# A change to a kernel

A Trainium2 kernel in raw Bass. Each change is traced through the code before it is run; then its result is given, and at the end why.

## The inputs

The reference program's inputs, by name, type and shape:

~~~text
x: float32 [32, 128, 128]
ctx_1024: float32 [32, 77, 128]
mask_Bx1xSxS2_ff1: float32 [32, 1, 128, 77]
L0_attn_Wq: float32 [128, 128]
L0_attn_Wk: float32 [128, 128]
L0_attn_Wv: float32 [128, 128]
L0_attn_Wo: float32 [128, 128]
L0_attn_gn_weight: float32 [128]
L0_attn_gn_bias: float32 [128]
L0_xattn_wq_w: float32 [128, 128]
L0_xattn_wq_b: float32 [128]
L0_xattn_wk_w: float32 [128, 128]
L0_xattn_wk_b: float32 [128]
L0_xattn_wv_w: float32 [128, 128]
L0_xattn_wv_b: float32 [128]
L0_xattn_wo_w: float32 [128, 128]
L0_xattn_wo_b: float32 [128]
L0_ffn_ln1_g: float32 [128]
L0_ffn_ln1_b: float32 [128]
L0_ffn_attn_w: float32 [128, 128]
L0_ffn_ln2_g: float32 [128]
L0_ffn_ln2_b: float32 [128]
L0_ffn_gate_w: float32 [8, 128]
L0_ffn_gate_proj: float32 [8, 512, 128]
L0_ffn_up_proj: float32 [8, 512, 128]
L0_ffn_down_proj: float32 [8, 128, 512]
L1_attn_W_write: float32 [128, 128]
L1_attn_W_read: float32 [128, 128]
L1_attn_decay: float32 []
L1_attn_log_alpha: float32 []
L1_xattn_Wq: float32 [128, 128]
L1_xattn_Wk: float32 [128, 128]
L1_xattn_Wv: float32 [128, 128]
L1_xattn_Wp: float32 [128, 128]
L1_xattn_bp: float32 [128]
L1_xattn_lq1: float32 [4]
L1_xattn_lk1: float32 [4]
L1_xattn_lq2: float32 [4]
L1_xattn_lk2: float32 [4]
L1_xattn_subln_w: float32 [8]
L1_ffn_Wg: float32 [8, 128]
L1_ffn_W1: float32 [8, 256, 128]
L1_ffn_W2: float32 [8, 128, 256]
L1_ffn_W3: float32 [8, 256, 128]
~~~

## The kernel

This version passes the check below. Parts that the changes do not touch are left out, as marked.

~~~python
import math
from collections import namedtuple
from contextlib import ExitStack
import concourse.bass as bass
import numpy as np
from concourse import mybir
F32 = mybir.dt.float32
F16 = mybir.dt.float16
BF16 = mybir.dt.bfloat16
I32 = mybir.dt.int32
ALU = mybir.AluOpType
ACT = mybir.ActivationFunctionType
AX = mybir.AxisListType
P = 128
EPS = 1e-5
def build(nc, D, out):
    NB, S, C = D["x_tok"].shape[1], D["x_T"].shape[2], D["x_T"].shape[0]
    SK = D["ctx_T"].shape[2]
    GB = 4
    NG = NB // GB
# ... lines 21 to 25 left out
    with ExitStack() as ctx:
        def sb(name, shape, dt=F32, scope=ctx):
            return scope.enter_context(nc.sbuf_tensor(name, shape, dt))
        def signal(name):
            return ctx.enter_context(nc.semaphore(name))
        ps = ctx.enter_context(nc.psum_tensor("ps", [P, 8, 512], F32))
# ... lines 32 to 34 left out
        ctx_T = sb("ctx_T_sb", [P, NB, SK])
# ... lines 36 to 41 left out
        xmask = sb("xmask_sb", [P, 5, P])
# ... lines 43 to 71 left out
        def W(n):
            return proj[:, PJ[n], :]
        def col(n):
            return cols[:, CO[n]:CO[n] + 1]
        def group(G):
            return slice(G * GB, (G + 1) * GB)
# ... lines 78 to 100 left out
        normed = signal("x_normalized")
        LN_AT = {"ret": 0, "x0": NG, "moe": 2 * NG, "fin": 4 * NG, "mem": 5 * NG, "x1": 6 * NG, "choice": 7 * NG}
# ... lines 103 to 116 left out
        def layer_rstd(e, at, G):
            e.wait_ge(N.aggr, at + 1)
            e.tensor_scalar(veps[:, group(G)], mv[:, group(G), 1], EPS, None, ALU.add).then_inc(N.eps, 1)
            e.wait_ge(N.eps, at + 1)
            e.tensor_tensor(rstd[:, group(G)], veps[:, group(G)], minus_half[:, 0:GB], ALU.pow).then_inc(N.rstd, 1)
        def normalize(e, at, G, src, dst):
            e.wait_ge(N.rstd, at + 1)
            for i in range(GB):
                b = G * GB + i
                ins = e.tensor_scalar(dst(i), src(i), mv[:, b, 0:1], rstd[:, b:b + 1], ALU.subtract, ALU.mult)
            return ins
        def x_tile(G):
            return lambda i: x_tok[:, G * GB + i, :]
# ... lines 130 to 133 left out
        def add_to_x(e, G, summand, times=1.0):
# ... lines 135 to 138 left out
        def loads_sync(e):
            e.dma_start(proj[:, :, :], D["proj"]).then_inc(L.proj, 16)
            e.dma_start(x_T[:, 0:16, :], D["x_T"][:, 0:16, :]).then_inc(L.x_T0, 16)
            e.dma_start(x_T[:, 16:32, :], D["x_T"][:, 16:32, :]).then_inc(L.x_T1, 16)
            e.dma_start(picks[:, :], D["picks"]).then_inc(L.picks, 16)
            e.dma_start(cols[:, :], D["cols"]).then_inc(L.cols, 16)
            e.dma_start(mats[:, :, :], D["mats"]).then_inc(L.mats, 16)
            e.dma_start(decay_T[:, :, :], D["decay"]).then_inc(L.decay, 16)
            e.dma_start(x_tok[:, :, :], D["x_tok"]).then_inc(L.x_tok, 16)
            e.dma_start(ctx_T[:, :, :], D["ctx_T"]).then_inc(L.later, 16)
            e.dma_start(xmask[:, :, :], D["xmask"]).then_inc(L.later, 16)
            e.dma_start(rows[:, :, :], D["rows"]).then_inc(L.later, 16)
            e.dma_start(gate_pad[:, :], D["gate_pad"]).then_inc(L.later, 16)
            e.dma_start(gates[:, :, :], D["gates"]).then_inc(L.later, 16)
            e.dma_start(lams[:, :, :], D["lams"]).then_inc(L.later, 16)
            e.dma_start(gate_f.rearrange("p (e i) -> p e i", e=NE0), D["gate_T"]).then_inc(L.moe0, 16)
            e.dma_start(up_f.rearrange("p (e i) -> p e i", e=NE0), D["up_T"]).then_inc(L.moe0, 16)
            e.dma_start(down_f.rearrange("p (e k c) -> p e k c", e=NE0, c=C), D["down_T"]).then_inc(L.moe0, 16)
# ... lines 157 to 175 left out
        def ret_tensor(e):
            def project(G, which):
                n = 3 * G + which
                bank = 6 + n % 2
# ... lines 180 to 202 left out
            def values(b):
# ... lines 204 to 231 left out
            for G in range(NG + 2):
# ... lines 233 to 240 left out
                if G >= 2:
                    g = G - 2
                    e.wait_ge(normed, NORMED["ret"] + g + 1)
                    if g >= 2:
                        e.wait_ge(xT_free, RENEWED["ret"] + g - 1)
                    turn(e, 4 + g % 2, x_tile(g)).then_inc(xT_full, 1)
        def ret_vector(e):
# ... lines 248 to 284 left out
            for G in range(NG + 1):
# ... lines 286 to 290 left out
                if G >= 1:
                    normalize(e, LN_AT["ret"] + G - 1, G - 1, x_tile(G - 1), x_tile(G - 1)).then_inc(normed, 1)
        def ret_scalar(e):
            def project(G, which):
                n = 3 * G + which
                bank = 6 + n % 2
# ... lines 297 to 322 left out
            for b in range(NB + 1):
                G, i = divmod(b, GB)
                if i == 0 and G >= 1:
                    e.wait_ge(R.av, b)
                    e.copy(yT[:, group(G - 1), :], bank4(4 + (G - 1) % 2)).then_inc(R.y_copied, 1)
# ... lines 328 to 333 left out
            for G in range(NG + 2):
                if G + 1 < NG:
                    affine(G + 1)
                if G >= 2:
                    g = G - 2
                    e.wait_ge(xT_full, RENEWED["ret"] + g + 1)
                    e.copy(x_T[:, group(g), :], bank4(4 + g % 2)).then_inc(xT_free, 1)
# ... lines 341 to 384 left out
        def x0_tensor(e):
            def job7(what, G):
# ... lines 387 to 404 left out
                else:
                    e.wait_ge(normed, NORMED["x0"] + G + 1)
# ... lines 407 to 429 left out
            def values(b):
# ... lines 431 to 444 left out
                ins.then_inc(X.val_full, 1)
# ... lines 446 to 453 left out
            for b in range(X_LAST):
# ... lines 455 to 462 left out
                if 0 <= b - 1 < NB:
                    values(b - 1)
# ... lines 465 to 468 left out
        def x0_vector(e):
            def masked(u):
                b, half = divmod(u, 2)
                e.wait_ge(X.scored, u + 1)
                e.tensor_tensor(c_t[:, u % 2, :].rearrange("p (g j k) -> p g j k", g=2, j=4),
                                ps[:, 2 * half:2 * half + 2, 0:4 * SK].rearrange("p g (j k) -> p g j k", j=4),
                                c_mask[:, b:b + 1, :].unsqueeze(1).broadcast_to([P, 2, 4, SK]),
# ... lines 476 to 490 left out
            def inverse_sums(m):
                e.wait_ge(X.val_full, 2 * m + 2)
# ... lines 493 to 499 left out
            def add_up(G):
                n = USE7["out", G] + 1
                e.wait_ge(X.biased, G + 1)
# ... lines 503 to 505 left out
                layer_stats(e, LN_AT["x0"] + G, G, x_tile(G))
            e.tensor_scalar(qbias[:, :], col("xq_b"), Q_FACTOR, None, ALU.mult).then_inc(X.init, 1)
            e.tensor_scalar(kbias[:, :], picks[:, 2:6], col("xk_b"), None, ALU.mult).then_inc(X.init, 1)
# ... lines 509 to 531 left out
        def x0_scalar(e):
            def job7(what, G):
# ... lines 534 to 537 left out
                if what == "q":
                    if G == 0:
                        e.wait_ge(X.init, 2)
# ... lines 541 to 543 left out
                elif what == "k":
# ... lines 545 to 549 left out
                elif what in ("V0", "V1", "V2"):
                    if G == 0:
                        e.wait_ge(X.zeroed, 2)
                    if G >= 2:
                        e.wait_ge(X.val_full, GB * (G - 1))
                    for j in range(4):
                        rows_j = slice(32 * j, 32 * j + 32)
                        src = ps[rows_j, 7, :].rearrange("p (b g j d) -> p b g j d", b=GB, g=4, j=4)
                        dst = c_V[rows_j, s, int(what[1]), :, :].rearrange("p b (g j d) -> p b g j d", g=4, j=4)
                        ins = e.copy(dst[:, :, :, j, :], src[:, :, :, j, :])
                else:
                    ins = e.copy(x_T[:, group(G), :], bank4(7))
                ins.then_inc(X.free7, 1)
            def exponentials(u):
                b, half = divmod(u, 2)
                e.wait_ge(X.turned, u + 1)
                if b >= 2:
                    e.wait_ge(X.val_full, b - 1)
# ... lines 568 to 577 left out
            def normalized(G):
# ... lines 579 to 583 left out
                ins.then_inc(normed, 1)
            for what in ("q", "k", "V0", "V1", "V2"):
# ... lines 586 to 601 left out
        def x0_gpsimd(e):
# ... lines 603 to 606 left out
            def shifted(u):
# ... lines 608 to 610 left out
                e.tensor_tensor(c_d[:, u % 2, :, :, 0:WIN], windows(u),
                                c_m[:, u % 2, :].unsqueeze(1).unsqueeze(3).broadcast_to([P, 3, 8, WIN]),
                                ALU.subtract).then_inc(X.soft, 1)
            def norm_shift(G):
                at = LN_AT["x0"] + G
                layer_rstd(e, at, G)
                e.tensor_scalar(c_shift[:, group(G)], mv[:, group(G), 0], -1.0, None, ALU.mult).then_inc(X.shift, 1)
                e.wait_ge(N.rstd, at + 1)
                e.wait_ge(X.shift, 2 * G + 1)
                e.tensor_tensor(c_shift[:, group(G)], c_shift[:, group(G)], rstd[:, group(G)],
                                ALU.mult).then_inc(X.shift, 1)
            e.memset(c_d[:, :, :, :, :], 0.0).then_inc(X.zeroed, 1)
            e.memset(c_V[:, :, :, :, :], 0.0).then_inc(X.zeroed, 1)
            e.wait_ge(L.later, LATER)
            e.wait_ge(X.zeroed, 1)
            for b in range(X_LAST):
# ... lines 627 to 629 left out
                if i == 1 and G < NG:
                    e.tensor_tensor(x_tok[:, group(G), :], x_tok[:, group(G), :],
                                    rows[:, 0:1, :].broadcast_to([P, GB, C]), ALU.add).then_inc(X.biased, 1)
# ... lines 633 to 636 left out
        def x0_sync(e):
            e.dma_start(c_mask[:, 0:GB, :], D["mask"][:, 0:GB, :]).then_inc(L.mask, 16)
            for G in range(2):
                e.dma_start(c_rep[:, G, :, :, :], D["ctx_win"][:, group(G), :, :]).then_inc(x0_in[G], 16)
            e.wait_ge(L.mask, 16)
            e.dma_start(c_mask[:, GB:, :], D["mask"][:, GB:, :]).then_inc(L.mask, 16)
            for G in range(NG - 2):
                e.wait_ge(X.full7, USE7["V2", G] + 1)
                e.dma_start(c_rep[:, G % 2, :, :, :], D["ctx_win"][:, group(G + 2), :, :]).then_inc(x0_in[G % 2], 16)
# ... lines 646 to 652 stand in the diff
        a_kB = sb("x1_kB", [P, 2, GB, 8 * SK], scope=a1_early)
# ... lines 654 to 660 stand in the diff
        sub_w = sb("x1_sub_w", [P, 1], scope=a1_early)
        a1_scope = ExitStack()
        a_qT = sb("x1_qT", [P, 2, GN], scope=a1_scope)
# ... lines 664 to 676 left out
        ctx_in = [signal("ctx_even_landed"), signal("ctx_odd_landed")]
# ... lines 678 to 685 left out
        QUERY_BANKS = (0, 1, 7)
        def misc_of(w):
            G, i = divmod(w, GB)
            jobs = ((("q", G + 1), ("V4", G)), (("V0", G + 1), ("out", G - 2)),
                    (("rms", G - 1), ("V1", G + 1)), (("renew", G - 2), ("k", G + 2)))[i]
            made = ("q", "k", "V0", "V1", "V4")
            return [(what, g) if (0 < g < NG if what in made else 0 <= g < NG) else None for what, g in jobs]
        def count_misc():
            uses = {2: {("V0", 0): 0, ("V4", 0): 1, ("q", 0): 2}, 3: {("k", 0): 0, ("V1", 0): 1}}
            before = {}
            for w in range(-1, A_LAST):
                before[w] = len(uses[2]), len(uses[3])
                for bank, job in zip((2, 3), misc_of(w)):
                    if job:
                        uses[bank][job] = len(uses[bank])
            return uses[2], uses[3], before
        USE2, USE3, MISC_BEFORE = count_misc()
        def bank_of(what, g):
            return 2 if (what, g) in USE2 else 3
        def filled(what, g):
            return A.full2 if (what, g) in USE2 else A.full3
        def emptied(what, g):
            return A.free2 if (what, g) in USE2 else A.free3
# ... lines 709 to 712 left out
        def x1_tensor(e, early=None):
            def misc(w, what, g):
                bank = bank_of(what, g)
                e.wait_ge(emptied(what, g), empties(what, g))
                if 0 <= w < NB:
                    e.wait_ge(A.exped, AB.exped + 4 * w + 3)
                if what == "q":
                    ins = e.matmul(ps[:, bank, :], W("x1_q"), x_T[:, group(g), :], start=True, stop=True)
# ... lines 721 to 734 stand in the diff
                    ins = e.matmul(ps[:, bank, :], mean8, a_sq[:, :], start=True, stop=True)
                elif what == "out":
                    e.wait_ge(A.cN, AB.cN + g + 1)
                    for i in range(GB):
                        ins = e.matmul(ps[:, bank, i * C:(i + 1) * C], a_cN[:, i * S:(i + 1) * S], W("x1_o"),
                                       start=True, stop=True)
                else:
                    e.wait_ge(normed, NORMED["x1"] + g + 1)
                    ins = turn(e, bank, x_tile(g))
                ins.then_inc(filled(what, g), 1)
            def by_query(b, s, n, part):
# ... lines 746 to 750 left out
                to = ps[:, QUERY_BANKS[u % 3], 0:4 * SK].rearrange("p (j k) -> p j k", j=4)
                if part == 0:
                    if u >= 3:
                        e.wait_ge(A.nat_free, AB.nat_free + u - 2)
                    e.matmul(to[:, :, 0:64].rearrange("p j (t k) -> p j t k", t=2), q_g, first, start=True, stop=True)
                else:
                    e.matmul(to[:, :, 64:SK], q_g, rest, start=True, stop=True).then_inc(A.nat_full, 1)
# ... lines 758 to 782 left out
            def slot(w, s):
# ... lines 784 to 792 left out
                elif asked:
# ... lines 794 to 803 left out
            def values(b, att, summing):
                G, i = divmod(b, GB)
                if att == 0 and summing == 0:
                    e.wait_ge(A.exped, AB.exped + 4 * b + 4)
                    for what in ("V0", "V1", "V4"):
                        e.wait_ge(emptied(what, G), empties(what, G) + 1)
# ... lines 810 to 812 left out
                dest = slice((2 * att + summing) * S, (2 * att + summing + 1) * S)
                for T, v, m in terms:
                    rows_T = slice(0, T_ROWS[T])
                    for g in range(4):
                        ch = slice(32 * g, 32 * g + 32)
                        ins = e.matmul(ps[ch, 6, dest],
                                       xmask[rows_T, m, ch] if summing else a_V[rows_T, G % 2, v, i, ch],
                                       a_pT[rows_T, b % 2, g, T, :], start=T == 2 * att, stop=T == 4)
                if att == 1 and summing == 1:
                    ins.then_inc(A.val_full, 1)
# ... lines 823 to 830 left out
            if early:
                for what in early:
                    misc(-1, what, 0)
                return
            misc(-1, "q", 0)
            e.wait_ge(A.init, AB.init + 3)
            for w in range(-1, A_LAST):
                if w + 1 < NB:
                    G = (w + 1) // GB
                    e.wait_ge(emptied("q", G), empties("q", G) + 1)
                    e.wait_ge(A.keys, AB.keys + G + 1)
# ... lines 842 to 844 left out
                if valued:
                    values(w - 1, 0, 0)
                slot(w, 2)
                slot(w, 3)
                for job in misc_of(w):
                    if job:
                        misc(w, *job)
                if valued:
                    values(w - 1, 0, 1)
                    values(w - 1, 1, 0)
                if w + 1 < NB:
                    turn_peaks(w + 1)
                if valued:
                    values(w - 1, 1, 1)
# ... lines 859 to 863 left out
        def token_scores(e, groups):
            for G in groups:
                e.wait_ge(emptied("renew", G), empties("renew", G) + 1)
# ... lines 867 to 870 left out
        def x1_vector(e, early=None):
# ... lines 872 to 879 left out
                                ALU.max).then_inc(A.nat_free, 1)
            def values_of(what, G):
                src = bank4(bank_of(what, G))
# ... lines 883 to 895 stand in the diff
                if b >= 2:
                    e.wait_ge(A.z, AB.z + 2 * (b - 1))
                e.tensor_tensor(a_t[:, b % 2, 0, :], ps[:, 6, 0:S], a_L[:, b % 2, 1, :], ALU.mult)
                e.scalar_tensor_tensor(a_t[:, b % 2, 1, :], ps[:, 6, 2 * S:3 * S], neg_lam[:, 0:1], a_L[:, b % 2, 0, :],
                                       ALU.mult, ALU.mult).then_inc(A.val_free, 1)
            def square_sum(G):
                e.wait_ge(filled("rms", G), fills("rms", G) + 1)
                e.tensor_tensor(a_rr[:, :], ps[:, bank_of("rms", G), :], a_e2[:, :], ALU.add).then_inc(
                    emptied("rms", G), 1)
            def scaled_context(G):
                e.wait_ge(A.rms, AB.rms + 2 * G + 2)
                if G:
                    e.wait_ge(filled("out", G - 1), fills("out", G - 1) + 1)
                e.scalar_tensor_tensor(a_cN[:, :], a_z[:, G % 2, :], sub_w[:, 0:1], a_rr[:, :], ALU.mult,
                                       ALU.mult).then_inc(A.cN, 1)
            def add_up(G):
                e.wait_ge(A.biased, AB.biased + G + 1)
                e.wait_ge(filled("out", G), fills("out", G) + 1)
                add_to_x(e, G, bank4(bank_of("out", G))).then_inc(emptied("out", G), 1)
# ... lines 915 to 922 stand in the diff
                e.wait_ge(L.later, LATER)
                e.wait_ge(A.init, AB.init + 3)
                for a in range(2):
# ... lines 926 to 929 left out
            if early == "lambda":
                chain = Link(e, A.init, AB.init + 7)
                e.wait_ge(A.lam, AB.lam + 1)
# ... lines 933 to 936 left out
            for w in range(-1, A_LAST):
# ... lines 938 to 943 left out
                        products(w - 2)
                    if s == 3 and i == 0 and 0 <= G - 2 < NG:
                        scaled_context(G - 2)
# ... lines 947 to 953 stand in the diff
                    if job and job[0] == "out":
                        add_up(job[1])
# ... lines 956 to 962 stand in the diff
                    if G >= 2:
                        e.wait_ge(A.tr_full, AB.tr_full + 4 * GB * (G - 1))
                    e.mul(a_qT[:, G % 2, :], src, 0.5).then_inc(emptied(what, G), 1)
                elif what == "k":
                    if G:
# ... lines 968 to 973 stand in the diff
                e.wait_ge(emptied("rms", G), empties("rms", G) + 1)
                e.activation(a_rr[:, :], a_rr[:, :], ACT.Ln).then_inc(A.rms, 1)
            def inverse_root(G):
                e.wait_ge(A.rms, AB.rms + 2 * G + 1)
                e.activation(a_rr[:, :], a_rr[:, :], ACT.Exp, scale=-0.5).then_inc(A.rms, 1)
            def exponentials(b, s):
                pair = s % 2
                gs = slice(2 * pair, 2 * pair + 2)
                e.wait_ge(A.tr_full, AB.tr_full + 4 * b + s + 1)
                if b >= 2:
                    e.wait_ge(A.val_full, AB.val_full + b - 1)
# ... lines 985 to 992 left out
            def squares(G):
                g = G % 2
                e.wait_ge(A.z, AB.z + 2 * GB * (G + 1))
                if G:
                    e.wait_ge(emptied("rms", G - 1), empties("rms", G - 1) + 1)
                e.activation(a_sq[:, :], a_z[:, g, :], ACT.Square).then_inc(A.squares, 1)
                e.activation(a_e2[:, :], a_LL[:, g, :], ACT.Square, scale=math.sqrt(EPS)).then_inc(A.squares, 1)
            def sums(b):
                e.wait_ge(A.val_full, AB.val_full + b + 1)
# ... lines 1002 to 1004 left out
                e.copy(a_L[:, b % 2, :, :], ps[:, 6, :].rearrange("p (a t q) -> p a t q", a=2, t=2)[:, :, 1, :]).then_inc(
                    A.sums_in, 1)
            def peaks_in(b):
                e.wait_ge(A.mT_full, AB.mT_full + b + 1)
# ... lines 1009 to 1014 stand in the diff
                e.activation(lw[:, 10:12], lw[:, 8:10], ACT.Exp).then_inc(A.lam, 1)
                return
            misc("q", 0)
            for w in range(-1, A_LAST):
# ... lines 1019 to 1024 left out
                for job in misc_of(w):
                    if job:
                        misc(*job)
# ... lines 1028 to 1033 left out
                if i == 1 and 0 <= G - 1 < NG:
                    squares(G - 1)
        def x1_gpsimd(e, early=None):
            def spread_keys(G, js):
                e.wait_ge(emptied("k", G), empties("k", G) + 1)
                if G >= 2:
                    e.wait_ge(A.tr_full, AB.tr_full + 4 * GB * (G - 1))
                for j in js:
                    a, h = divmod(j, 4)
                    c1 = 512 + 13 * j
                    to = a_kB[:, G % 2, :, 256 * a:256 * a + 256].rearrange("p b (t j k) -> p b t j k", t=2, j=4)
                    e.tensor_scalar(to[:, :, :, h, :], a_kT[:, :, 0:64].rearrange("p b (t k) -> p b t k", t=2),
# ... lines 1046 to 1048 left out
                if 7 in js:
                    ins.then_inc(A.keys, 1)
# ... lines 1051 to 1064 left out
            def combine(b):
                G, i = divmod(b, GB)
                q = slice(i * S, (i + 1) * S)
                e.wait_ge(A.val_free, AB.val_free + b + 1)
                if G >= 2:
                    e.wait_ge(A.cN, AB.cN + G - 1)
                    e.wait_ge(A.squares, AB.squares + 2 * (G - 1))
                e.tensor_tensor(a_z[:, G % 2, q], a_t[:, b % 2, 0, :], a_t[:, b % 2, 1, :], ALU.add).then_inc(A.z, 1)
# ... lines 1073 to 1078 stand in the diff
                        c0 = 256 * a + 128 * k
                        e.tensor_copy(a_less[:, c0:c0 + P].rearrange("p (j k) -> p j k", j=4),
                                      less[:, 4 * a:4 * a + 4].unsqueeze(2).broadcast_to([P, 4, 32]))
                e.tensor_copy(a_less[:, 512:616].rearrange("p (j k) -> p j k", j=8),
                              less.unsqueeze(2).broadcast_to([P, 8, 13])).then_inc(A.init, 1)
                e.wait_ge(A.init, AB.init + 1)
                e.wait_ge(L.later, LATER)
                return
            if early:
                spread_keys(0, early)
                return
            for w in range(-1, A_LAST):
                G, i = divmod(w, GB)
                if i == 2 and 0 <= G - 2 < NG:
                    layer_rstd(e, LN_AT["x1"] + G - 2, G - 2)
                if 0 <= w - 2 < NB:
                    combine(w - 2)
                if i == 0 and 0 <= G - 1 < NG:
                    e.tensor_tensor(x_tok[:, group(G - 1), :], x_tok[:, group(G - 1), :],
                                    rows[:, 1:2, :].broadcast_to([P, GB, C]), ALU.add).then_inc(A.biased, 1)
                if w + 1 < NB:
                    split(w + 1)
                if i == 3 and 0 < G + 2 < NG:
                    spread_keys(G + 2, range(0, 2))
                if i in (0, 1) and 0 < G + 1 < NG:
# ... lines 1104 to 1115 stand in the diff
                    e.dma_start(tokens_of(rows_d, done), x_tok[:, group(done), :]).then_inc(A.rows_out, 16)
                    e.dma_start(tokens_of(sums_d, done), x_tok[:, group(done), :]).then_inc(A.sums_out, 16)
        def x1_left(e):
# ... lines 1119 to 1124 stand in the diff
        mT0 = sb("mem_exp", [P, P], scope=y_scope)
        vC = sb("mem_v", [P, 2, GB, C], scope=y_scope)
        sM = sb("mem_s", [P, 2, GB, S], scope=y_scope)
        zeros = sb("mem_zeros", [P, 1, C], scope=y_scope)
        y_scope.close()
        zeros_in, zeros_out = signal("zeros_made"), signal("odd_sums_cleared")
        a1_early.close()
        def clear_odd_sums(e):
            e.wait_ge(zeros_in, 1)
            for G in range(NG):
                e.dma_start(tokens_of(odd_sums_d, G), zeros[:, :, :].broadcast_to([P, GB, C])).then_inc(zeros_out, 16)
        def prepare_tensor(e):
            e.matmul(ps[:, 7, 0:P], W("w_write"), W("w_read"), start=True, stop=True).then_inc(Y.wc_full, 1)
# ... lines 1138 to 1167 left out
        rows_out = [M.rows_out0, M.rows_out1, M.rows_out2]
# ... lines 1169 to 1194 left out
        inv = sb("rt_inv", [P, 6, NT], scope=r_scope)
# ... lines 1196 to 1209 left out
        AT1, AT2 = {0: LN_AT["moe"]}, {}
        def count_norms():
            for k in range(NG + 2):
                if k + 1 < NG:
                    AT1[k + 1] = LN_AT["moe"] + len(AT1) + len(AT2)
                if 1 <= k <= NG:
                    AT2[k - 1] = LN_AT["moe"] + len(AT1) + len(AT2)
        count_norms()
        def dense_tensor(e):
            for k in range(NG + 2):
# ... lines 1220 to 1231 left out
                if k < NG:
# ... lines 1233 to 1235 left out
                    for i in range(GB):
                        ins = e.matmul(ps[:, 2 + s, i * C:(i + 1) * C], nT[:, s, i, :], W("attn_w"),
# ... lines 1238 to 1247 left out
        def dense_vector(e):
            layer_stats(e, AT1[0], 0, x_tile(0))
            for k in range(NG + 2):
                if k < NG:
                    if k >= 2:
                        e.wait_ge(M.t1, k - 1)
                    normalize(e, AT1[k], k, x_tile(k), lambda i: n1_t[:, k % 2, i, :]).then_inc(M.n1, 1)
                if k >= 2:
                    g = group(k - 2)
# ... lines 1257 to 1259 left out
                if k + 1 < NG:
                    layer_stats(e, AT1[k + 1], k + 1, x_tile(k + 1))
                if 1 <= k <= NG:
# ... lines 1263 to 1267 left out
                    e.tensor_tensor(hB[:, G % 3, :, :], bank4(2 + s), x_tok[:, group(G), :], ALU.add)
# ... lines 1269 to 1271 left out
        def dense_scalar(e):
            for k in range(NG + 2):
                if k >= 2:
                    G = k - 2
                    e.wait_ge(M.n2_shift, G + 1)
                    if G >= 3:
                        e.wait_ge(rows_out[G % 3], 16 * (G // 3))
# ... lines 1279 to 1297 left out
        def dense_gpsimd(e):
            layer_rstd(e, AT1[0], 0)
            for k in range(NG + 2):
                if k + 1 < NG:
                    layer_rstd(e, AT1[k + 1], k + 1)
                if 1 <= k <= NG:
                    layer_rstd(e, AT2[k - 1], k - 1)
# ... lines 1305 to 1307 left out
        def dense_sync(e):
            for G in range(NG):
                e.wait_ge(M.n2, G + 1)
                e.dma_start(tokens_of(moe_rows, G), n2_t[:, G % 3, :, :]).then_inc(rows_out[G % 3], 16)
        PICKED, DIFF, SLOTS = 13, 14, 41
        HB = NB // 2
        def route_vector(e):
# ... lines 1315 to 1367 left out
            chain(e.tensor_tensor(tmp0, tmp1, first.unsqueeze(1).broadcast_to(B3), ALU.add))
# ... lines 1369 to 1485 left out
        def tiles_scalar(e):
# ... lines 1487 to 1492 left out
            def weights_in(j):
# ... lines 1494 to 1496 left out
                e.copy(tile_w[:, j % 2, 0, :], gate_f[:, bass.ds(at, I0)])
                e.copy(tile_w[:, j % 2, 1, :], up_f[:, bass.ds(at, I0)]).then_inc(M.wide, 1)
# ... lines 1499 to 1526 left out
        def tiles_gpsimd(e):
# ... lines 1528 to 1533 left out
            for i in range(3):
                e.wait_ge(rows_out[i], 16 * len(range(i, NG, 3)))
# ... lines 1536 to 1545 left out
                        in_=yS[:, t % NX, :], in_offset=None, bounds_check=2 * NB * S - 1,
                        oob_is_err=False).then_inc(scattered[t % NX], 16)
        def tiles_left(e):
            for i in range(NX):
# ... lines 1550 to 1560 stand in the diff
            for G in range(NG):
                if G >= 4:
                    e.wait_ge(M.mixed, 2 * (G - 3))
                for k in range(2):
                    e.dma_start(y2[:, G % 4, k, :, :],
                                tokens_of(moe_y[k * NB * S:(k + 1) * NB * S, :], G)).then_inc(y_in[G % 4], 16)
                if G == 3:
                    x1_early_sync(e)
# ... lines 1569 to 1574 stand in the diff
                add_to_x(e, G, y2[:, G % 4, 0, :, :]).then_inc(M.mixed, 1)
                e.wait_ge(M.mixed, 2 * G + 1)
                for i in range(GB):
                    b = G * GB + i
# ... lines 1579 to 1582 left out
                layer_stats(e, AT_FIN[G], G, x_tile(G))
            def masked_products(G):
                s = G % 2
                e.wait_ge(Y.s_full, YB.s_full + G + 1)
                if G >= 2:
                    e.wait_ge(Y.out, YB.out + G - 1)
                e.tensor_tensor(sM[:, s, :, :], bank4(2 + s), mT[:, :].unsqueeze(1).broadcast_to([P, GB, S]),
                                ALU.mult).then_inc(Y.s, 1)
            def remembered(G):
                e.wait_ge(Y.out, YB.out + G + 1)
                add_to_x(e, G, bank4(4 + G % 2), 2.0).then_inc(Y.added, 1)
                e.wait_ge(Y.added, YB.added + G + 1)
# ... lines 1595 to 1611 stand in the diff
        def mixed_tensor(e):
            def turn_sums(G):
                e.wait_ge(M.fin_normed, G + 1)
                if G:
                    e.wait_ge(M.finT_free, G)
                turn(e, 6, x_tile(G)).then_inc(M.finT_full, 1)
            def turn_back(G):
                e.wait_ge(normed, NORMED["mem"] + G + 1)
                if G:
                    e.wait_ge(xT_free, RENEWED["mem"] + G)
                turn(e, 7, x_tile(G)).then_inc(xT_full, 1)
# ... lines 1623 to 1638 left out
            def outputs(G):
                s = G % 2
                e.wait_ge(Y.s, YB.s + G + 1)
                e.wait_ge(Y.v, YB.v + G + 1)
                if G >= 2:
                    e.wait_ge(Y.added, YB.added + G - 1)
                for i in range(GB):
                    ins = e.matmul(ps[:, 4 + s, i * C:(i + 1) * C], sM[:, s, i, :], vC[:, s, i, :],
                                   start=True, stop=True)
                ins.then_inc(Y.out, 1)
# ... lines 1649 to 1668 stand in the diff
                e.wait_ge(y_in[G % 4], 32 * (G // 4 + 1))
                for i in range(GB):
                    b = G * GB + i
# ... lines 1672 to 1681 left out
            def renew_sums(G):
                e.wait_ge(M.finT_full, G + 1)
                e.copy(x_T[:, group(G), :], bank4(6)).then_inc(M.finT_free, 1)
            def written(G):
# ... lines 1686 to 1689 left out
                e.copy(vC[:, s, :, :], bank4(s)).then_inc(Y.v, 1)
            def renew_back(G):
                e.wait_ge(xT_full, RENEWED["mem"] + G + 1)
# ... lines 1693 to 1715 stand in the diff
                    e.tensor_scalar(fin_shift[:, group(k)], mv[:, group(k), 0], -1.0, None, ALU.mult).then_inc(
                        M.shift, 1)
                    e.wait_ge(N.rstd, at + 1)
# ... lines 1719 to 1727 stand in the diff
        c_gathered = [Z.gathered0, Z.gathered1, Z.gathered2, Z.gathered3, Z.gathered4]
        c_added = [Z.even_added, Z.odd_added]
        z_scope = ExitStack()
# ... lines 1731 to 1735 left out
        TILES = CAP // P
# ... lines 1737 to 1777 left out
        def select_tensor(e):
# ... lines 1779 to 1801 left out
            for hf in range(2):
                for q in range(NE1 // EH):
                    c0 = (q * 2 + hf) * EH * HI
                    for b in range(HB):
                        es, at = slice(q * EH, (q + 1) * EH), hf * HB + b
# ... lines 1807 to 1820 left out
        def select_vector(e):
# ... lines 1822 to 1832 left out
            chain(e.tensor_copy(row_t[:, 0:P].rearrange("p (e j) -> p e j", e=NE1),
                                row_t[:, P:P + NE1].unsqueeze(2).broadcast_to([1, NE1, JR])))
# ... lines 1835 to 1912 left out
        def select_gpsimd(e):
            e.memset(one[:, :], 1.0).then_inc(Z.pool, 1)
            e.tensor_copy(same16[:, :], same).then_inc(Z.pool, 1)
            for hf in range(2):
                e.tensor_copy(tok16[:, :, hf, :], tokens.unsqueeze(1).broadcast_to([P, NE1, HB])).then_inc(Z.pool, 1)
# ... lines 1918 to 1920 left out
        def experts_tensor(e):
            def down(x):
                bank = 6 + x % 2
# ... lines 1924 to 1959 left out
        def experts_scalar(e):
            for x in range(NE1):
                e.wait_ge(Z.xg_turned, x + 1)
                e.copy(c_xgT[:, x, :], ps[:, 4, :]).then_inc(Z.xT, 1)
                src = ps[:, 5, x * TILES * NE1:(x + 1) * TILES * NE1].rearrange("p (i e) -> p i e", e=NE1)
                e.wait_ge(Z.w_full, x + 1)
                e.activation(wS[:, x, :], src[:, :, x], ACT.Exp, bias=edge[:, x:x + 1]).then_inc(Z.w, 1)
# ... lines 1967 to 1971 left out
            for G in range(NG):
# ... lines 1973 to 1977 left out
                ins.then_inc(normed, 1)
        def experts_vector(e):
# ... lines 1980 to 1997 left out
            at = LN_AT["choice"]
            for G in range(NG + 1):
                if G < NG:
                    e.wait_ge(back[G], 32)
                    e.tensor_tensor(x_tok[:, group(G), :], x_tok[:, group(G), :], x_T[:, group(G), :],
                                    ALU.add).then_inc(Z.summed, 1)
                    e.wait_ge(Z.summed, G + 1)
                    layer_stats(e, at + G, G, x_tile(G))
                if G >= 1:
                    g = group(G - 1)
# ... lines 2008 to 2010 left out
        def experts_gpsimd(e):
# ... lines 2012 to 2029 left out
            e.wait_ge(A.rows_out, AB.rows_out + 16 * NG)
            for x in range(NXG - 1):
                gather(x)
            e.wait_ge(A.sums_out, AB.sums_out + 16 * NG)
# ... lines 2034 to 2038 left out
            for G in range(NG):
                layer_rstd(e, LN_AT["choice"] + G, G)
        back = [signal(f"sum_back{G}") for G in range(NG)]
        stored = signal("out_stored")
        def experts_sync(e):
            for added, table, to in ((Z.even_added, sums_d, x_tok), (Z.odd_added, odd_sums_d, x_T)):
                e.wait_ge(added, 16 * TILES * (NE1 // 2))
                for G in range(NG):
                    e.dma_start(to[:, group(G), :], tokens_of(table, G)).then_inc(back[G], 16)
            for G in range(NG):
                e.wait_ge(normed, NORMED["choice"] + G + 1)
                e.dma_start(out[:, group(G), :], x_tok[:, group(G), :]).then_inc(stored, 16)
# ... lines 2051 to 2085 left out
        def scalar_program(e):
# ... lines 2087 to 2098 left out
            x1_scalar(e)
# ... lines 2100 to 2103 left out
        def gpsimd_program(e):
# ... lines 2105 to 2115 left out
            x1_gpsimd(e)
# ... lines 2117 to 2120 left out
        def sync_program(e):
            loads_sync(e)
            ret_left(e)
            x0_sync(e)
# ... lines 2125 to 2131 stand in the diff
            x1_left(e)
            select_left(e)
            experts_sync(e)
# ... lines 2135 to 2140 left out
PROJ = ["ret_q", "ret_k", "ret_v", "ret_o", "x0_q", "x0_k", "x0_v", "x0_o", "attn_w",
        "w_write", "w_read", "x1_q", "x1_k", "x1_v", "x1_o"]
COLS = ["gn_w", "gn_b", "xq_b", "xk_b", "ln1_g", "ln1_b", "ln2_g", "ln2_b", "subln_w", "decay", "log_alpha", "xv_b"]
def constants(S, C):
# ... lines 2145 to 2154 left out
    picks = np.concatenate([(p[:, None] % 32) // 16 == np.arange(2), (p[:, None] % 32) // 8 == np.arange(4),
                            (p[:, None] % 32) // 4 == np.arange(8), np.broadcast_to(p, (P, P)),
                            p[:, None] + 1 + P * np.arange(16), p[:, None] // 16 == np.arange(8),
                            np.broadcast_to(0.5 ** np.arange(27), (P, 27)),
# ... lines 2159 to 2163 left out
    xmask = np.stack([p[:, None] // 32 == head, (two == 0) & (part == head), (two == 1) & (part == head),
                      in_win, in_win & (p[:, None] % 32 >= 2)], 1).astype(f)
    return decay, mats, picks, xmask
def kernel(**inputs):
# ... lines 2168 to 2170 left out
    B, S, C = i["x"].shape
    order = np.array([(a * 16 + 4 * g + j) * 4 + d for g in range(4) for a in range(2) for j in range(4)
                      for d in range(4)])
    decay, mats, picks, xmask = constants(S, C)
# ... lines 2175 to 2180 left out
    rep = lambda v: np.broadcast_to(np.asarray(v).reshape(1, -1), (P, np.asarray(v).size))
# ... lines 2182 to 2186 left out
    ctx_rep = np.concatenate([np.tile(ctx[:, :, 0:32], 4), np.tile(ctx[:, :, 32:64], 4), np.tile(ctx[:, :, 64:], 8)], 2)
    ctx_win = np.zeros((C, B, 3, 4, 32), ctx.dtype)
    for n in range(3):
        k0 = 2 if n else 0
        ctx_win[:, :, n, :, k0:27] = ctx[:, :, None, 25 * n + k0:25 * n + 27]
    chunked = lambda w: w.reshape(w.shape[0], C, -1, P).transpose(3, 0, 2, 1)
    data = {
        "x_tok": i["x"].transpose(1, 0, 2), "x_T": i["x"].transpose(2, 0, 1),
        "ctx_T": ctx, "ctx_rep": ctx_rep, "ctx_win": ctx_win.reshape(C, B, 3, P), "mask": i["mask_Bx1xSxS2_ff1"][:, 0].transpose(1, 0, 2),
# ... lines 2196 to 2203 left out
        "gate_pad": gate_pad, "decay": decay, "mats": mats, "picks": picks, "xmask": xmask,
    }
    nc = bacc.Bacc("TRN2", target_bir_lowering=False, num_devices=1)
    arrays, D = {}, {}
    for name, a in data.items():
        a = np.ascontiguousarray(a)
        arrays[name] = a
        D[name] = nc.dram_tensor(name, a.shape, mybir.dt.from_np(a.dtype), kind="ExternalInput").ap()
    out = nc.dram_tensor("out", (S, B, C), F32, kind="ExternalOutput").ap()
    build(nc, D, out)
    r = run_bass_kernel_spmd(nc, [arrays], core_ids=[0])
    return np.ascontiguousarray(r.results[0]["out"].transpose(1, 0, 2))
~~~

## The check

Each version is built for the chip and then run in the instruction-level simulator with its race detector on. The run must end, and the outputs must be finite and agree with the reference within bounds. A version can fail by a data race, a semaphore race, a deadlock, NaN or inf, wrong values, a read of memory that it has not written, or a refusal by the build. The simulator fills memory that was never written with NaN and refuses most reads of bytes that still belong to an earlier tile.

## Change 1, to the kernel above

~~~diff
--- before.py
+++ after.py
@@ -646,7 +646,7 @@
         def x0_left(e):
             e.wait_ge(X.free7, len(USE7))
         A_NAMES = ("nat_full nat_free split tr_full exped val_full sums_in val_free full2 free2 full3 free3 mT_full mT_free "
-                   "keys z squares rms cN biased init lam rows_out sums_out")
+                   "keys z squares rms cN biased init lam rows_out sums_out zeroed")
         A, AB = second_life("x1", A_NAMES, R, R_END)
         a1_early = ExitStack()
         a_kT = sb("x1_kT", [P, GB, SK], scope=a1_early)
@@ -654,7 +654,7 @@
         a_V = sb("x1_V", [P, 2, 4, GB, C], scope=a1_early)
         a_part = sb("x1_parts", [P, 2, 4, 32], BF16, scope=a1_early)
         a_less = sb("x1_less", [P, 8 * SK], BF16, scope=a1_early)
-        ctx_r = sb("x1_ctx", [P, 2, GB, 360], scope=a1_early)
+        ctx_r = sb("x1_ctx", [P, 2, GB, 104], scope=a1_early)
         ident16 = sb("x1_ident16", [P, P], BF16, scope=a1_early)
         lw = sb("x1_lw", [P, 12], scope=a1_early)
         neg_lam = sb("x1_neg_lam", [P, 1], scope=a1_early)
@@ -721,14 +721,17 @@
                 elif what == "k":
                     ins = e.matmul(ps[:, bank, 0:GB * SK], W("x1_k"), ctx_T[:, group(g), :], start=True, stop=True)
                 elif what in ("V0", "V1"):
-                    k0 = P * (what == "V1")
+                    k0 = 32 * (what == "V1")
+                    channels = W("x1_v").rearrange("c (g j d) -> c g j d", g=4, j=4)
+                    for i in range(GB):
+                        for j in range(4):
+                            ins = e.matmul(ps[32 * j:32 * j + 32, bank, 32 * i:32 * i + 32].rearrange(
+                                "k (g d) -> k g d", g=4), ctx_T[:, g * GB + i, k0:k0 + 32], channels[:, :, j, :],
+                                start=True, stop=True)
+                elif what == "V4":
                     e.wait_ge(ctx_in[g % 2], 16 * (g // 2 + 1))
                     for i in range(GB):
-                        ins = e.matmul(ps[:, bank, i * C:(i + 1) * C], ctx_r[:, g % 2, i, k0:k0 + P], W("x1_v"),
-                                       start=True, stop=True)
-                elif what == "V4":
-                    for i in range(GB):
-                        ins = e.matmul(ps[0:104, bank, i * C:(i + 1) * C], ctx_r[:, g % 2, i, 256:360], W("x1_v"),
+                        ins = e.matmul(ps[0:104, bank, i * C:(i + 1) * C], ctx_r[:, g % 2, i, :], W("x1_v"),
                                        start=True, stop=True)
                 elif what == "rms":
                     e.wait_ge(A.squares, AB.squares + 2 * g + 2)
@@ -883,13 +886,9 @@
                 e.wait_ge(filled(what, G), fills(what, G) + 1)
                 if G >= 2:
                     e.wait_ge(A.val_full, AB.val_full + GB * (G - 1))
-                if what == "V4":
-                    for a in range(2):
-                        ins = e.tensor_tensor(a_V[0:104, G % 2, 2 + a, :, :], src[0:104, :, :],
-                                              xmask[0:104, 1 + a:2 + a, :].broadcast_to([104, GB, C]), ALU.mult)
-                else:
-                    ins = e.tensor_tensor(a_V[:, G % 2, int(what[1]), :, :], src,
-                                          xmask[:, 0:1, :].broadcast_to([P, GB, C]), ALU.mult)
+                for a in range(2):
+                    ins = e.tensor_tensor(a_V[0:104, G % 2, 2 + a, :, :], src[0:104, :, :],
+                                          xmask[0:104, 1 + a:2 + a, :].broadcast_to([104, GB, C]), ALU.mult)
                 ins.then_inc(emptied(what, G), 1)
             def products(b):
                 e.wait_ge(A.sums_in, AB.sums_in + b + 1)
@@ -915,8 +914,7 @@
                 e.wait_ge(emptied("out", G), empties("out", G) + 1)
                 layer_stats(e, LN_AT["x1"] + G, G, x_tile(G))
             if early == "values":
-                for what in ("V0", "V1", "V4"):
-                    values_of(what, 0)
+                values_of("V4", 0)
                 return
             if early == "sums":
                 chain = Link(e, A.init, AB.init + 3)
@@ -947,7 +945,7 @@
                 if i == 2 and 0 <= G - 2 < NG:
                     normalize(e, LN_AT["x1"] + G - 2, G - 2, x_tile(G - 2), x_tile(G - 2)).then_inc(normed, 1)
                 for job in misc_of(w):
-                    if job and job[0] in ("V0", "V1", "V4"):
+                    if job and job[0] == "V4":
                         values_of(*job)
                     if job and job[0] == "rms":
                         square_sum(job[1])
@@ -956,7 +954,7 @@
         def x1_scalar(e, early=False):
             def misc(what, G):
                 src = ps[:, bank_of(what, G), :]
-                if what not in ("q", "k", "renew"):
+                if what not in ("q", "k", "renew", "V0", "V1"):
                     return
                 e.wait_ge(filled(what, G), fills(what, G) + 1)
                 if what == "q":
@@ -968,6 +966,17 @@
                         e.wait_ge(A.keys, AB.keys + G)
                     e.copy(a_kT[:, :, :], src[:, 0:GB * SK].rearrange("p (b k) -> p b k", b=GB)).then_inc(
                         emptied(what, G), 1)
+                elif what in ("V0", "V1"):
+                    if G == 0:
+                        e.wait_ge(A.zeroed, AB.zeroed + 1)
+                    if G >= 2:
+                        e.wait_ge(A.val_full, AB.val_full + GB * (G - 1))
+                    for j in range(4):
+                        keys = slice(32 * j, 32 * j + 32)
+                        to = a_V[keys, G % 2, int(what[1]), :, :].rearrange("k b (g j d) -> k b g j d", g=4, j=4)
+                        ins = e.copy(to[:, :, :, j, :], ps[keys, bank_of(what, G), 0:P].rearrange(
+                            "k (b g d) -> k b g d", b=GB, g=4))
+                    ins.then_inc(emptied(what, G), 1)
                 else:
                     e.copy(x_T[:, group(G), :], bank4(bank_of(what, G))).then_inc(emptied(what, G), 1)
             def log_of_squares(G):
@@ -1009,6 +1018,10 @@
                 if b >= 2:
                     e.wait_ge(A.tr_full, AB.tr_full + 4 * (b - 1))
                 e.copy(a_mT[:, b % 2, :], ps[:, 4, 0:S]).then_inc(A.mT_free, 1)
+            if early == "values":
+                misc("V0", 0)
+                misc("V1", 0)
+                return
             if early:
                 misc("k", 0)
                 e.wait_ge(A.init, AB.init + 7)
@@ -1073,6 +1086,7 @@
                 e.tensor_tensor(a_LL[:, G % 2, q], a_L[:, b % 2, 0, :], a_L[:, b % 2, 1, :], ALU.mult).then_inc(A.z, 1)
             if early == "tables":
                 e.memset(a_part[:, :, :, :], 0.0).then_inc(A.init, 1)
+                e.memset(a_V[:, :, 0:2, :, :], 0.0).then_inc(A.zeroed, 1)
                 e.tensor_copy(ident16[:, :], ident).then_inc(A.init, 1)
                 for a in range(2):
                     for k in range(2):
@@ -1104,12 +1118,12 @@
                     spread_keys(G + 1, range(3 * i + 2, 3 * i + 5))
         def x1_early_sync(e):
             for G in range(2):
-                e.dma_start(ctx_r[:, G, :, :], D["ctx_rep"][:, group(G), :]).then_inc(ctx_in[G], 16)
+                e.dma_start(ctx_r[:, G, :, :], D["ctx_rep"][:, group(G), 256:360]).then_inc(ctx_in[G], 16)
         def x1_sync(e):
             for G in range(NG + 2):
                 if G + 2 < NG:
                     e.wait_ge(filled("V4", G), fills("V4", G) + 1)
-                    e.dma_start(ctx_r[:, G % 2, :, :], D["ctx_rep"][:, group(G + 2), :]).then_inc(ctx_in[G % 2], 16)
+                    e.dma_start(ctx_r[:, G % 2, :, :], D["ctx_rep"][:, group(G + 2), 256:360]).then_inc(ctx_in[G % 2], 16)
                 if G >= 2:
                     done = G - 2
                     e.wait_ge(normed, NORMED["x1"] + done + 1)
@@ -1119,6 +1133,7 @@
             e.wait_ge(emptied("renew", NG - 1), empties("renew", NG - 1) + 1)
         Y, YB = second_life("mem", "chain act mask wc_full wc v_full v s_full s out added", X, X_END)
         y_scope = ExitStack()
+        y_gap = sb("mem_gap", [P, 2048], scope=y_scope)
         wc = sb("mem_wc", [P, P], scope=y_scope)
         m_sm = sb("mem_scalars", [P, 6], scope=y_scope)
         mT = sb("mem_mask", [P, P], scope=y_scope)
@@ -1550,11 +1565,11 @@
                 e.wait_ge(scattered[i], 16 * len(range(i, NT, NX)))
         AT_FIN, AT_MEM = {}, {}
         def count_sums_and_memory():
-            for k in range(NG + 2):
+            for k in range(NG + 3):
                 if k < NG:
                     AT_FIN[k] = LN_AT["fin"] + len(AT_FIN) + len(AT_MEM)
-                if k >= 2:
-                    AT_MEM[k - 2] = LN_AT["fin"] + len(AT_FIN) + len(AT_MEM)
+                if k >= 3:
+                    AT_MEM[k - 3] = LN_AT["fin"] + len(AT_FIN) + len(AT_MEM)
         count_sums_and_memory()
         def mixed_sync(e):
             tiles_left(e)
@@ -1569,6 +1584,7 @@
             e.dma_start(w1, D["w1_T"]).then_inc(L.moe1, 16)
             e.dma_start(w3, D["w3_T"]).then_inc(L.moe1, 16)
             e.dma_start(w2, D["w2_T"]).then_inc(L.moe1, 16)
+            clear_odd_sums(e)
         def mixed_vector(e):
             def weighted_sum(G):
                 e.wait_ge(M.scaled, G + 1)
@@ -1595,17 +1611,17 @@
                 layer_stats(e, AT_MEM[G], G, x_tile(G))
             tiles_left(e)
             e.wait_ge(Y.mask, YB.mask + 1)
-            for k in range(NG + 3):
-                if 0 <= k - 2 < NG:
-                    masked_products(k - 2)
+            for k in range(NG + 4):
+                if 0 <= k - 3 < NG:
+                    masked_products(k - 3)
                 if k < NG:
                     weighted_sum(k)
                 if k == 0:
                     x1_vector(e, early="sums")
+                if 0 <= k - 4 < NG:
+                    normalize(e, AT_MEM[k - 4], k - 4, x_tile(k - 4), x_tile(k - 4)).then_inc(normed, 1)
                 if 0 <= k - 3 < NG:
-                    normalize(e, AT_MEM[k - 3], k - 3, x_tile(k - 3), x_tile(k - 3)).then_inc(normed, 1)
-                if 0 <= k - 2 < NG:
-                    remembered(k - 2)
+                    remembered(k - 3)
                 if k == 2:
                     x1_vector(e, early="lambda")
             x1_vector(e, early="values")
@@ -1649,20 +1665,20 @@
             tiles_left(e)
             e.wait_ge(Y.wc, YB.wc + 1)
             e.wait_ge(setup, EDGE)
-            for k in range(NG + 4):
-                if 0 <= k - 2 < NG:
-                    outputs(k - 2)
+            for k in range(NG + 5):
+                if 0 <= k - 3 < NG:
+                    outputs(k - 3)
                 if 0 <= k - 1 < NG:
                     turn_sums(k - 1)
-                if 0 <= k - 4 < NG:
-                    turn_back(k - 4)
+                if 0 <= k - 5 < NG:
+                    turn_back(k - 5)
                 if k == 2:
                     e.wait_ge(emptied("k", 0), empties("k", 0) + 1)
                 if 0 <= k - 1 < NG:
                     written_and_read(k - 1)
                 if k == 1:
                     x1_tensor(e, early=("k",))
-                if k == NG + 1:
+                if k == NG + 2:
                     x1_tensor(e, early=("V0", "V1", "V4"))
         def mixed_scalar(e):
             def scale(G):
@@ -1693,23 +1709,25 @@
                 e.copy(x_T[:, group(G), :], bank4(7)).then_inc(xT_free, 1)
             tiles_left(e)
             scale(0)
-            for k in range(NG + 4):
+            for k in range(NG + 5):
                 if 0 <= k - 1 < NG:
                     normalized(k - 1)
                 if k + 1 < NG:
                     scale(k + 1)
                 if 0 <= k - 1 < NG:
                     renew_sums(k - 1)
-                if 0 <= k - 4 < NG:
-                    renew_back(k - 4)
+                if 0 <= k - 5 < NG:
+                    renew_back(k - 5)
                 if 0 <= k - 1 < NG:
                     written(k - 1)
                 if k == 1:
                     x1_scalar(e, early=True)
+                if k == NG + 2:
+                    x1_scalar(e, early="values")
         def mixed_gpsimd(e):
             tiles_left(e)
             x1_gpsimd(e, early="tables")
-            for k in range(NG + 2):
+            for k in range(NG + 3):
                 if k < NG:
                     at = AT_FIN[k]
                     layer_rstd(e, at, k)
@@ -1719,9 +1737,9 @@
                     e.wait_ge(M.shift, 2 * k + 1)
                     e.tensor_tensor(fin_shift[:, group(k)], fin_shift[:, group(k)], rstd[:, group(k)],
                                     ALU.mult).then_inc(M.shift, 1)
-                if k >= 2:
-                    layer_rstd(e, AT_MEM[k - 2], k - 2)
-                    x1_gpsimd(e, early=range(k - 2, k - 1))
+                if k >= 3:
+                    layer_rstd(e, AT_MEM[k - 3], k - 3)
+                    x1_gpsimd(e, early=range(k - 3, k - 2))
         Z = signals("choice", "chain answered edge pool exp counted count_in half steps hot "
                     "idx rsum xg_turned xT w_full w gate_up g h "
                     "down y gathered0 gathered1 gathered2 gathered3 gathered4 even_added odd_added summed shift")
@@ -2125,7 +2143,6 @@
             x0_left(e)
             dense_sync(e)
             route_left(e)
-            clear_odd_sums(e)
             mixed_sync(e)
             memory_left(e)
             x1_sync(e)
~~~

### Trace

1. Inventory, in diff order.
- `A_NAMES` gains `zeroed`; `ctx_r` shrinks from 360 to 104 columns.
- Tensor V0/V1 become 16 small matmuls per group from `ctx_T` into columns 0:128 of bank 2 or 3. V4 takes over the `ctx_in` wait.
- Vector `values_of` serves only V4. Scalar `misc` gains V0/V1, a `zeroed` wait and an early "values" entry.
- Gpsimd clears `a_V[:, :, 0:2]` in "tables". Both `ctx_rep` DMAs take 256:360.
- `y_gap` (2048 floats) heads `y_scope`.
- AT_MEM counting and the vector, tensor, scalar and gpsimd mixed loops delay memory work by one trip. `clear_odd_sums` moves to the end of `mixed_sync`.

2. Space. Old `ctx_r` is 2·4·360·4 = 11520 bytes, new 2·4·104·4 = 3328, a saving of 8192. `y_gap` is 2048·4 = 8192. So `wc` through `zeros` keep their addresses, while `ident16`, `lw`, `neg_lam`, `sub_w` and the `a1_scope` tiles move down 8192. The small tiles fall inside the old `ctx_r`, which the early DMA already filled after `tiles_left`. No growth results.

3. Do the new V matmuls compute the old diagonal? `ctx_rep` tiled keys 0:32 four times, then 32:64 four times. The old product kept row block j for channels of head j through `xmask[:, 0]`. The new one uses `ctx_T[:, b, k0:k0+32]` with k0 0 or 32, output rows 32j:32j+32, and `channels[:, :, j, :]` of shape [128, 4, 8]. For i=0, j=0: partitions 0..31, columns 0..31. For i=3, j=3: partitions 96..127, columns 96..127. The start partitions 0/32/64/96 are legal column tiles, K is 128, and output and moving operand both have 4·8 = 32 columns.

4. Does repeated `start=True` in one bank spoil data? The Trainium skill's PSUM page says `first_mm` clears bits, not data, over the bank's written quadrants. Each output is one matmul with no later accumulation, so earlier columns keep their values.

5. Scalar copy: `ps[keys, bank, 0:P]` as (b g d) reads column 32b+8g+d, as written. The destination picks channel 32g+8j+d. Shapes are [32,4,4,8] on both sides, fp32, a PSUM read and an SBUF write, which ScalarE may do. The remaining channels in those rows must be zero.

6. Who writes those zeros first? Gpsimd: `e.memset(a_V[:, :, 0:2, :, :], 0.0).then_inc(A.zeroed, 1)` covers both slots and both tables. Scalar V0(0) waits `AB.zeroed + 1`; V1(0) and later groups follow that wait on scalar. Tensor `values` waits for V0, V1 and V4 to be emptied, so the memset is ordered transitively. V4 writes tables 2 and 3, disjoint from the memset. The channels in each row that the copies never touch stay zero for later groups.

7. Is `a_V` memory free at "tables"? Its neighbour `a_part` is cleared in the same block after `tiles_left`, and `a_kB` is also written early. The allocation of `y2` is among the omitted lines, so the gap between them is not shown directly. `second_life` is omitted too, so the handling of a 25th name is not shown. Neither supports a fault from printed lines.

8. Buffer reuse: V0(2) comes at w=5. Scalar waits `val_full + 4`, the end of values(3), issued by tensor at w=4. V0(7) at w=25 waits 24, the end of values(23), at w=24. No cycle arises, and slot G%2 has lost its readers.

9. Bank hand-off at start: tensor runs V0(0), V1(0), V4(0) at k=10. `outputs(7)` runs first at k=10 and waits `Y.s` for group 7, so the reads of banks 2 and 3 by `masked_products` are over. V0 takes bank 2, V1 takes bank 3 after `k` was emptied, and V4 waits for scalar to empty V0. Scalar reaches early "values" at k=10 after `renew_back(5)`, fed by tensor `turn_back(5)` earlier in k=10. Vector empties V4 after its loop. Tensor `turn_back(6)` and `(7)` need normalize at vector k=10 and 11, which do not wait for V4's emptying.

10. Steady hand-off: at i=1 scalar empties V0(G+1); at i=2 the rms matmul waits for it, then V1 fills bank 3 after vector empties `out`. At i=3 `renew` follows rms, and `k` follows V1's emptying by scalar. Increments of `free2` and `free3` from different engines are separated by tensor fills. The placement of scalar `misc` relative to `exponentials` is omitted, but q already goes through the same loop with the same `exped` condition.

11. Did V0/V1 lose a needed wait? They no longer read `ctx_r`. V4(0) waits 16 and V4(2) waits 32 on the even semaphore. The reload of G+2 waits for V4(G) to be filled. The source slice has 104 columns, equal to the tile, and 256:360 is the tail tiled eight times.

12. Pipeline numbering: FIN 0,1,2 take offsets 0,1,2; k=3 gives FIN[3] 3 and MEM[0] 4; the last, k=10, gives MEM[7] 15. Vector makes statistics in that order: `weighted_sum(k)` then `remembered(k-3)`. Gpsimd runs FIN[k] then MEM[k-3]. `normalize(k-4)` at vector k needs gpsimd trip k-1. Early key spreading covers js 0..7 at k=3..10, so `A.keys` is still incremented.

13. With the longer delay, are two buffers enough? At tensor k=5, `outputs(2)` precedes `written_and_read(4)`, which reuses banks of group 2. `outputs(2)` needs masked(2), at the start of vector k=5; that needs `Y.out` for group 0, issued at tensor k=3. `sM` is guarded by `YB.out + G - 1`. The guard for `vC` is omitted; if it has the same form, scalar `written(4)` needs `outputs(2)`, issued just before at tensor k=5. Last: `outputs(7)` at 10, `remembered(7)` at 10, normalize at 11, `turn_back(7)` at 12. All ranges cover their trips.

14. `clear_odd_sums` now follows the weight loads. `zeros_in` is an early signal, and `zeros` keeps its address with nothing of `y_scope` above it. Could an x1 tile overwrite it during the DMA? Waits on `zeros_out` are omitted, probably in `memory_left`. The same count 16·NG is produced, so such a wait still protects the tile. A waiter located before mixed work would hang, but none is printed.

15. Forecast: the riskiest new access is tensor reading zeros around the diagonal in `a_V`, closed by `e.wait_ge(A.zeroed, AB.zeroed + 1)` and the emptied waits in `values`. Residual doubt lies in the moved clear and in `a_V`'s earlier first write. The printed lines point to a pass.

Verdict before the run: it passes the check (chance of passing: 79 in 100).

### Result

The version passed the check. It also gave the right result on a Trainium2 chip.

## Why change 1 passed

A near version failed with a data race:

~~~text
RaceCondition: Single-core race (core 0)
WRITE(rt_inv) without proper synchronization with prior op READ(mem_scalars) which is Activation instruction #412, but this WRITE is only synchronized with Activation instructions through #411.
Prior Instruction I-17293 : ACT Activation wait:S[x0_full7]>=57 out=[dt.float32@mem_scalars_set+3:[[6, 128], [1, 1]]] in=[dt.float32@mem_scalars_set+2:[[6, 128], [1, 1]], 0, 1, 0] func=ActivationFunctionType.Ln  update:S[x0_free7]++1
[cut]
~~~

From that version to this one:

~~~diff
--- before.py
+++ after.py
@@ -1134,4 +1134,5 @@
         Y, YB = second_life("mem", "chain act mask wc_full wc v_full v s_full s out added", X, X_END)
         y_scope = ExitStack()
+        y_gap = sb("mem_gap", [P, 2048], scope=y_scope)
         wc = sb("mem_wc", [P, P], scope=y_scope)
         m_sm = sb("mem_scalars", [P, 6], scope=y_scope)
~~~

The easiest place to break it is address reuse. Change 1 cuts `ctx_r` from 2·4·360·4 = 11520 to 2·4·104·4 = 3328 bytes per partition, so tiles allocated after it while `a1_early` is open start 8192 bytes lower. `y_gap = sb("mem_gap", [P, 2048], scope=y_scope)` takes exactly 2048·4 = 8192 bytes and stands before `wc` and `m_sm`. The memory tiles therefore keep the addresses they had in the passing kernel.

The near version differs only by lacking that line. Its message names a WRITE of `rt_inv` against an earlier READ of `mem_scalars`, the Ln activation of `m_sm`. Without the gap the two tiles share bytes. The write is ordered with Activation only through #411, and the read is #412, so it may overwrite the scalars before the Ln has read them. The writer is likely a Vector instruction in `route_vector`; the message prints only the tile's name.

The rule comes from the message: tiles that share bytes need an ordering between the old access and the new write. Here the address offset removes the need for one. The exact addresses and the preparation code are not printed.

The new `a_V` path holds separately: gpsimd's memset increments `A.zeroed`, the scalar copies wait for it, and tensor `values` waits for V0, V1 and V4 to be emptied.

The trace in hindsight. The forecast was right. Step 2 decided the case: 11520 − 3328 = 8192 bytes saved, and 2048·4 = 8192 put back, so "`wc` through `zeros` keep their addresses". It did not say what shifted addresses would hit, namely the `rt_inv` overlap, and step 15 ranked the zeros of `a_V` as the riskiest access.



Step 7 rested on the omitted allocation of `y2` and the omitted `second_life`. Step 13 assumed the form of the `vC` guard. Step 14 guessed where `zeros_out` is awaited. The pass settles for the checker that the early first write to `a_V`, the 25th semaphore name and the moved clear cause no failure. The chip run gave the right result.

To carry over. When a tile in a shared stack of scopes shrinks, check which later tiles move and what else uses their new bytes. A pad of exactly the saved bytes may be all that keeps an unordered pair of tiles apart.
